# A change to a kernel

A Trainium2 kernel in raw Bass. Each change is traced through the code before it is run; then its result is given, and at the end why.

## The inputs

From the reference program:

~~~python
kernel_name = 'mk_adaln_d2_jaxref_r8_0af8b9'
~~~

The reference program's inputs, by name, type and shape:

~~~text
L0_attn_x: float32 [4, 1024, 128]
L0_attn_qkv_w: float32 [128, 384]
L0_attn_qkv_b: float32 [384]
L0_attn_out_w: float32 [128, 128]
L0_attn_out_b: float32 [128]
L0_attn_proj: float32 [16, 8, 64]
L0_ffn_Wr: float32 [128, 64]
L0_ffn_br: float32 [64]
L0_ffn_Wup: float32 [64, 128, 32]
L0_ffn_bup: float32 [64, 32]
L0_ffn_Wgate: float32 [64, 128, 32]
L0_ffn_bgate: float32 [64, 32]
L0_ffn_Wdown: float32 [64, 32, 128]
L0_ffn_bdown: float32 [64, 128]
L0_c: float32 [4, 128]
L0_wmod: float32 [128, 768]
L1_attn_W_qkv: float32 [384, 128]
L1_attn_W_out: float32 [128, 128]
L1_attn_b_out: float32 [128]
L1_ffn_w_gate: float32 [352, 128]
L1_ffn_w_up: float32 [352, 128]
L1_ffn_w_down: float32 [128, 352]
L1_c: float32 [4, 128]
L1_wmod: float32 [128, 768]
~~~

## The kernel

This version passes the check below. Parts that the changes do not touch are left out, as marked.

~~~python
from contextlib import ExitStack
import concourse.bass as bass
from concourse import mybir
F32 = mybir.dt.float32
F16 = mybir.dt.float16
BF16 = mybir.dt.bfloat16
U32 = mybir.dt.uint32
ALU = mybir.AluOpType
ACT = mybir.ActivationFunctionType
AX = mybir.AxisListType
ds = bass.ds
P = 128
NB = 4
L = 1024
T = NB * L
ST = 512
# ... lines 17 to 19 left out
E, HH = 64, 32
# ... lines 21 to 25 left out
FIRST = 1
I_FF = 352
NBLK = [128, 128, 96]
QW = 6 * P + I_FF
class Chain:
    def __init__(self, eng, sem, turn=None, per=0, first=0):
        self.eng, self.sem, self.turn, self.per, self.n, self.first = eng, sem, turn, per, 0, first
    def __call__(self, ins):
        self.n += 1
        ins.then_inc(self.sem, 1)
        base = 0 if self.turn is None else self.turn * self.per
        self.eng.wait_ge(self.sem, base + self.first + self.n)
    def end(self):
        assert self.turn is None or self.n == self.per, self.n
def split_mm(nc, out, w_hi, w_lo, x_hi, x_lo, start=True, stop=True):
    nc.tensor.matmul(out, w_hi, x_hi, start=start, stop=False)
    nc.tensor.matmul(out, w_lo, x_hi, start=False, stop=False)
    return nc.tensor.matmul(out, w_hi, x_lo, start=False, stop=stop)
def fp4_quant(nc, step, src, dst, n, w):
    nb = n // 16
# ... lines 46 to 69 stand in the diff
    out_t = out.rearrange("b (s p) d -> (b s) p d", p=P)
    ctx = ExitStack()
    with ctx:
        def sb(name, shape, dt=F32):
            return ctx.enter_context(nc.sbuf_tensor(name, shape, dt))
        def scoped(stage):
            taken = []
            def stand(dma=()):
                for h in taken:
                    nc.sync.sem_inc(h, 16 if h in dma else FIRST)
                nc.all_engine_barrier()
            def clear():
                nums = sorted(h.num for h in taken)
                runs = [n for n in nums if n - 1 not in nums]
                for first in runs:
                    last = next(n for n in nums if n >= first and n + 1 not in nums)
                    nc.gpsimd.sem_clear(range(first, last + 1))
                nc.all_engine_barrier()
            def sem(name):
                taken.append(stage.enter_context(nc.semaphore(name)))
                return taken[-1]
            stage.callback(clear)
            return sem, stand
        bank = [ctx.enter_context(nc.psum_tensor(f"bank{i}", [P, ST], F32)) for i in range(8)]
        XT = sb("XT", [P, T])
        Hhi, Hlo = sb("Hhi", [P, T], F16), sb("Hlo", [P, T], F16)
        ident = sb("ident", [P, P])
        mean_w = sb("mean_w", [P, P])
# ... lines 98 to 103 stand in the diff
        bv = sb("bv", [P, P])
        Wo0 = sb("Wo0", [P, P])
        causal = sb("causal", [P, 4, P])
        Wrs = [sb(f"Wrs{j}", [P, E], F16) for j in "hl"]
        brb = sb("brb", [P, E])
        RS = sb("RS", [P, T // 2])
        F2 = sb("F2", [P, T], F16)
        Wu = [sb(f"Wu{j}", [P, E * HH], F16) for j in "hl"]
        Wg = [sb(f"Wg{j}", [P, E * HH], F16) for j in "hl"]
        Wd = sb("Wd", [P, EBLK, P])
        bu, bg = sb("bu", [P, EBLK]), sb("bg", [P, EBLK])
        bd = [sb(f"bd{j}", [P, P], F16) for j in "hl"]
        spread = sb("spread", [P, EBLK, P], F16)
        ones16 = sb("ones16", [P, P], F16)
        ones32 = sb("ones32", [P, P])
        W1 = [sb(f"W1{j}", [P, 3 * P], F16) for j in "hl"]
        Wo1 = sb("Wo1", [P, P])
        wgT, wuT = sb("wgT", [P, I_FF]), sb("wuT", [P, I_FF])
        wdT = sb("wdT", [P, 3, P])
        with ExitStack() as tmp:
            sem, _ = scoped(tmp)
            def tb(name, shape, dt=F32):
                return tmp.enter_context(nc.sbuf_tensor(name, shape, dt))
            w0 = tb("w0", [P, 3 * P])
            wqkT = tb("wqkT", [P, 2 * P])
            projbd = tb("projbd", [P, NH * MF])
            bqk = tb("bqk", [P, 2])
            cT = tb("cT", [P, 2, NB])
            wm = tb("wm", [P, 2, 6 * P])
            bo = tb("bo", [P, 2])
            sgn, mag = tb("sgn", [P, 2, NB]), tb("mag", [P, 2, NB])
            wr_f, bd_f = tb("wr_f", [P, E]), tb("bd_f", [P, P])
# ... lines 136 to 142 stand in the diff
            s_const = sem("prep_const")
            s_load = sem("prep_load")
            s_ew = sem("prep_ew")
            s_l1 = sem("prep_l1")
            s_silu = sem("prep_silu")
            s_mod = sem("prep_mod")
            s_wqt, s_wqtd = sem("prep_wqt"), sem("prep_wqtd")
            s_wf, s_wfd = sem("prep_wf"), sem("prep_wfd")
            s_q4, s_tr, s_trd = sem("prep_q4"), sem("prep_tr"), sem("prep_trd")
            s_dve = sem("prep_dve")
# ... lines 153 to 157 left out
            with nc.allow_non_contiguous_dma("small transposed weights"), nc.Block() as block:
                @block.gpsimd
                def _(pool):
                    step = Chain(pool, s_const)
# ... lines 162 to 164 left out
                    step(nc.gpsimd.memset(ident[:], 1.0))
                    step(nc.gpsimd.affine_select(out=ident[:], in_=ident[:], compare_op=ALU.is_equal, fill=0.0,
# ... lines 167 to 181 left out
                def _(sp):
                    def load(which, s, dst, src):
                        sp.dma_start(dst, src).then_inc(s, 16)
# ... lines 185 to 199 left out
                    sp.wait_ge(s_zero, 2)
# ... lines 201 to 218 left out
                def _(act):
# ... lines 220 to 222 left out
                    nc.scalar.activation(cT[:], cT[:], ACT.Silu).then_inc(s_silu, 1)
                    for i in range(8):
                        act.wait_ge(s_xt[i % 2], i // 2 + 1)
                        nc.scalar.copy(XT[:, i * ST:(i + 1) * ST], bank[i % 2][:, :]).then_inc(s_xtd[i % 2], 1)
                @block.tensor
                def _(pe):
# ... lines 229 to 246 left out
                    for i in range(2):
                        for k in range(2):
                            nc.tensor.matmul(bank[4 + 2 * i + k][:, :], wqkT[:, i * P:(i + 1) * P],
                                             projbd[:, k * ST:(k + 1) * ST], start=True, stop=True).then_inc(s_wf, 1)
# ... lines 251 to 256 left out
                    for i in range(3):
                        nc.tensor.transpose(bank[4][:, i * P:(i + 1) * P], w1_f[:, i, :], ident[:])
                    nc.tensor.transpose(bank[4][:, 3 * P:4 * P], wo1_f[:], ident[:]).then_inc(s_tr, 1)
                    pe.wait_ge(s_q4, 1)
                    for k, n in enumerate(NBLK):
                        for i in range(2):
                            nc.tensor.transpose(bank[5 + i][:, k * P:k * P + n],
                                                wq_q[0:n, (3 * i + k) * P:(3 * i + k + 1) * P], ident[0:n, 0:n])
                        t = nc.tensor.transpose(bank[7][0:n, k * P:(k + 1) * P],
                                                wq_q[:, 6 * P + k * P:6 * P + k * P + n], ident[:])
                    t.then_inc(s_tr, 1)
                @block.vector
                def _(dve):
                    step = Chain(dve, s_dve)
                    dve.wait_ge(s_mod, 1)
                    step(nc.vector.tensor_copy(mod[:].rearrange("p l j b -> p (l j b)"), bank[2][:, 0:12 * NB]))
                    for j in (1, 4):
                        step(nc.vector.tensor_scalar(mod[:, :, j, :], mod[:, :, j, :], 1.0, None, ALU.add))
                    for j in (2, 5):
                        step(nc.vector.tensor_scalar(sgn[:], mod[:, :, j, :], 0.0, 2.0, ALU.is_ge, ALU.mult))
                        step(nc.vector.scalar_tensor_tensor(mag[:], mod[:, :, j, :], -1.0, mod[:, :, j, :], ALU.mult, ALU.max))
                        step(nc.vector.tensor_scalar(mag[:], mag[:], 0.25, None, ALU.max))
# ... lines 279 to 284 stand in the diff
                    for i in range(2):
                        for k in range(2):
                            hi, lo = (Wf[i][j][:, k * ST:(k + 1) * ST] for j in range(2))
                            step(nc.vector.tensor_scalar(hi, bank[4 + 2 * i + k][:, :], WS, None, ALU.mult))
                            step(nc.vector.scalar_tensor_tensor(lo, bank[4 + 2 * i + k][:, :], WS, hi, ALU.mult,
                                                                ALU.subtract))
                    nc.vector.tensor_scalar(bf[:].rearrange("p a b -> p (a b)"), bank[3][:, 0:16], WS, None,
                                            ALU.mult).then_inc(s_wfd, 1)
                    def split(hi, lo, src):
                        step(nc.vector.tensor_scalar(hi, src, WS, None, ALU.mult))
                        step(nc.vector.scalar_tensor_tensor(lo, src, WS, hi, ALU.mult, ALU.subtract))
                    split(Wv[0][:], Wv[1][:], w0[:, 2 * P:3 * P])
                    dve.wait_ge(s_l1, n_load[2])
                    fp4_quant(nc, step, wq_n[:], wq_q[:], QW, work).then_inc(s_q4, 1)
# ... lines 299 to 312 left out
        def layer_norm(tag, l, j0, h32=None):
            with ExitStack() as tmp:
                sem, stand = scoped(tmp)
                def tb(name, dt=F32):
                    return [tmp.enter_context(nc.sbuf_tensor(f"{tag}_{name}{j}", [P, ST], dt)) for j in range(2)]
                xc, sq, rs, xn, hf = tb("xc"), tb("sq"), tb("rs"), tb("xn"), tb("hf")
# ... lines 319 to 325 left out
                with nc.Block() as block:
# ... lines 327 to 338 left out
                    def _(act):
                        with act.Fori(0, NB) as b:
# ... lines 341 to 349 left out
                            for j in range(2):
# ... lines 351 to 353 left out
                                dst = hf[j][:] if h32 is None else h32[:, cols(b, j)]
                                act.nop(nofuse=True)
                                nc.scalar.activation(dst, xn[j][:], ACT.Identity, bias=mod[:, l, j0, ds(b, 1)],
                                                     scale=mod[:, l, j0 + 1, ds(b, 1)]).then_inc(s_h[j], 1)
                    @block.vector
                    def _(dve):
                        with dve.Fori(0, NB) as b:
                            for j in range(2):
                                dve.wait_ge(s_mean[j], FIRST + b + 1)
                                dve.wait_ge(s_xn[j], FIRST + b)
                                nc.vector.tensor_tensor(xc[j][:], XT[:, cols(b, j)], mean[j][:, :],
                                                        ALU.subtract).then_inc(s_xc[j], 1)
                            for j in range(2):
                                dve.wait_ge(s_rs[j], FIRST + b + 1)
                                nc.vector.tensor_tensor(xn[j][:], xc[j][:], rs[j][:], ALU.mult).then_inc(s_xn[j], 1)
                            if h32 is None:
                                for j in range(2):
# ... lines 371 to 373 left out
                                    nc.vector.tensor_tensor(Hlo[:, cols(b, j)], hf[j][:], Hhi[:, cols(b, j)],
                                                            ALU.subtract).then_inc(s_lo[j], 1)
        def causal_attention():
            with ExitStack() as tmp:
                sem, stand = scoped(tmp)
                def tb(name, shape):
                    return tmp.enter_context(nc.sbuf_tensor("att_" + name, shape, F32))
# ... lines 381 to 392 left out
                psF, psT, psA, psO, psS, psM = bank[0:2], bank[2], bank[3:5], bank[5], bank[6], bank[7]
# ... lines 394 to 396 left out
                s_m = [sem(f"att_m{i}") for i in range(2)]
                stand()
                with nc.Block() as block:
# ... lines 400 to 407 left out
                    def _(pe):
                        pe.wait_ge(s["preset"], FIRST + 4)
                        with pe.Fori(0, NB) as b:
# ... lines 411 to 420 left out
                            def post2(c):
                                pe.wait_ge(s["o2"], FIRST + b * 8 + c + 1)
                                nc.tensor.transpose(psM[:, 0:P], ck[:], ident[:]).then_inc(s["C"], 1)
                                free[0] = (s["cd"], b * 8 + c + 1)
                            def out_proj(sc):
                                take_psM()
                                nc.tensor.matmul(psM[:, :], Wo0[:], cT[:], start=True, stop=True).then_inc(s["Y"], 1)
                                free[0] = (s["yd"], b * 2 + sc + 1)
                            for c in range(NC):
                                sc, cc = c // 4, c % 4
                                own = slice(cc * P, cc * P + P)
                                if cc == 0:
# ... lines 433 to 450 left out
                                    pe.wait_ge(s["qa"], FIRST + b * 16 + sc * 8 + 8)
                                    pe.wait_ge(s["qd"], FIRST + b * 16 + sc * 8 + 8)
                                    pe.wait_ge(s["ka"], FIRST + b * 16 + sc * 8 + 8)
# ... lines 454 to 458 left out
                                def scores(f):
                                    use = b * 16 + c * 2 + f // 2
                                    pe.wait_ge(s_m[f % 2], FIRST + use)
# ... lines 462 to 473 left out
                                if c < NC - 1:
                                    pe.wait_ge(s["ktd"], FIRST + b * 16 + c * 2 + 2)
                                    pe.wait_ge(s["vd"], FIRST + b * 8 + sc * 4 + 4)
# ... lines 477 to 488 left out
                                pe.wait_ge(s["vd"], FIRST + b * 8 + sc * 4 + 4)
                                pe.wait_ge(s["Od"], FIRST + b * 8 + c)
                                for i in range(2):
                                    pe.wait_ge(s_m[i], FIRST + b * 16 + c * 2 + 2)
                                if c > 0:
                                    pe.wait_ge(s["Sv"], FIRST + b * 7 + c)
                                for gg in range(2):
                                    for half in range(2):
                                        g = 2 * gg + half
                                        for r in range(4):
                                            h, at = 8 * gg + 2 * r + half, psO[32 * r:32 * r + 32, g * P:(g + 1) * P]
# ... lines 500 to 502 left out
                                        if c > 0:
                                            for r in range(4):
                                                at = psO[32 * r:32 * r + 32, g * P:(g + 1) * P]
# ... lines 506 to 522 left out
                    def _(act):
                        with act.Fori(0, NB) as b:
                            def finish(c):
                                act.wait_ge(s["C"], FIRST + b * 8 + c + 1)
                                nc.scalar.copy(cT[:, (c % 4) * P:(c % 4 + 1) * P], psM[:, 0:P]).then_inc(s["cd"], 1)
                            def gated(sc):
                                act.wait_ge(s["Y"], FIRST + b * 2 + sc + 1)
                                act.wait_ge(s["xu"], FIRST + b * 2 + sc)
                                act.nop(nofuse=True)
                                nc.scalar.activation(yt[:], psM[:, :], ACT.Identity, bias=ga_bo[:, 0, ds(b, 1)],
                                                     scale=mod[:, 0, 2, ds(b, 1)]).then_inc(s["yd"], 1)
                            for c in range(NC):
                                sc = c // 4
# ... lines 536 to 544 left out
                                for n in range(2):
                                    act.wait_ge(s["kt"], FIRST + b * 16 + c * 2 + n + 1)
                                    nc.scalar.copy(kt[:, n * ST:(n + 1) * ST], psT[:, :]).then_inc(s["ktd"], 1)
# ... lines 548 to 550 left out
                                nc.scalar.copy(ob[:], psO[:, :]).then_inc(s["Od"], 1)
# ... lines 552 to 556 left out
                    def _(dve):
                        with dve.Fori(0, NB) as b:
                            def divide(c):
# ... lines 560 to 562 left out
                                nc.vector.tensor_scalar(den[:], res[:, :, HD], WS * WS * 1e-6, None,
                                                        ALU.add).then_inc(s["den"], 1)
# ... lines 565 to 570 left out
                            def add_x(sc):
                                cols = ds(b * L + sc * ST, ST)
                                dve.wait_ge(s["yd"], FIRST + b * 2 + sc + 1)
                                nc.vector.tensor_tensor(XT[:, cols], XT[:, cols], yt[:], ALU.add).then_inc(s["xu"], 1)
                            for c in range(NC):
                                sc = c // 4
                                if c % 4 == 0:
                                    for p in range(8):
                                        dve.wait_ge(s["f"], FIRST + b * 32 + sc * 16 + 2 * p + 1)
# ... lines 580 to 609 left out
        def router():
            with ExitStack() as tmp:
                sem, stand = scoped(tmp)
                def tb(name, shape):
                    return [tmp.enter_context(nc.sbuf_tensor(f"rt_{name}{j}", shape, F32)) for j in range(2)]
                lg, ex, pr = tb("lg", [P, 4, E]), tb("ex", [P, 4, E]), tb("pr", [P, 4, E])
                mx, sm, rc = tb("mx", [P, 4]), tb("sm", [P, 4]), tb("rc", [P, 4])
                s_r, s_lg, s_ex, s_pr, s_t, s_td = (
                    [sem(f"rt_{n}{j}") for j in range(2)] for n in ("r", "lg", "ex", "pr", "t", "td"))
                s_dve = sem("rt_dve")
                bc = lambda ap: ap.unsqueeze(2).to_broadcast([P, 4, E])
# ... lines 621 to 668 left out
        def route():
            W = T // 2
            with ExitStack() as tmp:
                sem, stand = scoped(tmp)
                def tb(name, shape, dt=F32):
                    return tmp.enter_context(nc.sbuf_tensor("so_" + name, shape, dt))
# ... lines 675 to 694 left out
                s_pc, s_dve, s_top = sem("so_pc"), sem("so_dve"), sem("so_top")
# ... lines 696 to 701 left out
                with nc.allow_low_precision("counts up to 2048, exact in float16"), nc.Block() as block:
# ... lines 703 to 726 left out
                    def _(sp):
# ... lines 728 to 733 left out
                        for part, src in ((0, fhi), (1, flo)):
                            sp.wait_ge(s_f, part + 1)
                            for half in range(2):
                                dst = F2[E * part:E * part + E, :].rearrange("p (c a t) -> p c a t", a=2, t=P)
                                sp.dma_start(dst[:, :, half, :], src[E * half:E * half + E, :].rearrange(
                                    "p (c t) -> p c t", t=P)).then_inc(s_f2, 16)
                        sp.wait_ge(s_f2, 64)
# ... lines 741 to 758 left out
                    def _(dve):
                        step = Chain(dve, s_dve)
                        cur, at = RS, 1
                        def exchange(size, flip):
                            nonlocal cur, at
                            at = 1 - at
# ... lines 765 to 767 left out
                            first, second = a[:, :, 0:m], a[:, :, m:size]
# ... lines 769 to 787 left out
                        cur, at = key[1], 1
# ... lines 789 to 796 left out
                        with dve.Fori(0, ROUNDS) as r:
# ... lines 798 to 801 left out
                            nc.vector.tensor_reduce(cnt[:], cmp_[:], AX.X, ALU.add).then_inc(s_cnt, 1)
# ... lines 803 to 819 left out
                        nc.vector.tensor_tensor(sel[:], pre[:], gt[:], ALU.add).then_inc(s_sel, 1)
# ... lines 821 to 849 left out
                        nc.vector.scalar_tensor_tensor(flo[:], other[:], FS, fhi[:], ALU.mult,
                                                       ALU.subtract).then_inc(s_f, 1)
        def experts():
            with ExitStack() as tmp:
                sem, stand = scoped(tmp)
                def tb(name):
                    return [tmp.enter_context(nc.sbuf_tensor(f"ex_{name}{j}", [P, ST], F32)) for j in range(2)]
                u, pg, hh = tb("u"), tb("pg"), tb("hh")
                rec, y = tb("rec"), tb("y")
                psU, psG, psW, psY, psD = bank[0:2], bank[2:4], bank[4:6], bank[6], bank[7]
                s_U, s_in, s_u, s_g, s_hh, s_dn = (
                    [sem(f"ex_{n}{j}") for j in range(2)] for n in ("U", "in", "u", "g", "hh", "dn"))
                s_D, s_dd, s_rec, s_Y, s_y, s_x = (sem("ex_" + n) for n in ("D", "dd", "rec", "Y", "y", "x"))
                stand()
                with nc.Block() as block:
# ... lines 865 to 907 left out
                    def _(dve):
                        with dve.Fori(0, NB) as b:
                            for j in range(2):
                                n = b * 2 + j
                                cols = ds(b * L + j * ST, ST)
                                for k in range(EBLK):
# ... lines 914 to 916 left out
                                    nc.vector.scalar_tensor_tensor(pg[q][:], psG[q][:, :], bg[:, k:k + 1], u[q][:],
                                                                   ALU.add, ALU.mult).then_inc(s_g[q], 1)
# ... lines 919 to 930 left out
                                nc.vector.tensor_tensor(y[0][:], psY[:, :], rec[1][:], ALU.mult).then_inc(s_y, 1)
                                dve.wait_ge(s_y, FIRST + n + 1)
                                nc.vector.scalar_tensor_tensor(XT[:, cols], y[0][:], mod[:, 0, 5, ds(b, 1)],
                                                               XT[:, cols], ALU.mult, ALU.add).then_inc(s_x, 1)
        def linear_attention():
            EPS = 1e-6
            with ExitStack() as tmp:
                sem, stand = scoped(tmp)
                def tb(name, shape):
                    return tmp.enter_context(nc.sbuf_tensor("la_" + name, shape, F32))
# ... lines 941 to 944 left out
                dn, rc = tb("dn", [P, ST]), tb("rc", [P, ST])
                at = [tb(f"at{i}", [P, ST]) for i in range(2)]
                ot = [tb(f"ot{i}", [P, ST]) for i in range(2)]
# ... lines 948 to 950 left out
                s_one, s_kvd, s_nd, s_dn, s_at, s_o, s_ot = (
                    sem("la_" + n) for n in ("one", "kvd", "nd", "dn", "at", "o", "ot"))
                stand()
                with nc.Block() as block:
# ... lines 955 to 959 left out
                    def _(pe):
                        pe.wait_ge(s_one, FIRST + 2)
                        with pe.Fori(0, NB) as b:
# ... lines 963 to 986 left out
                            for j in range(2):
# ... lines 988 to 993 left out
                                nc.tensor.matmul(psO[:, :], Wo1[:], at[j][:], start=True, stop=True).then_inc(s_o, 1)
                    @block.scalar
                    def _(act):
                        with act.Fori(0, NB) as b:
                            for c in range(NC):
# ... lines 999 to 1001 left out
                                nc.scalar.copy(vt[i][:, 0:P], psKV[i][:, P:2 * P]).then_inc(s_v[i], 1)
                            for j in range(2):
# ... lines 1004 to 1006 left out
                                nc.scalar.activation(ot[j][:], psO[:, :], ACT.Identity, bias=ga_bo[:, 1, ds(b, 1)],
                                                     scale=mod[:, 1, 2, ds(b, 1)]).then_inc(s_ot, 1)
                    @block.vector
                    def _(dve):
                        with dve.Fori(0, NB) as b:
                            for j in range(2):
                                dve.wait_ge(s_q[j], FIRST + b + 1)
                                nc.vector.tensor_scalar(qT[:, j * ST:(j + 1) * ST], psQ[j][:, :], 0.0, WS * EPS,
                                                        ALU.max, ALU.add).then_inc(s_qd[j], 1)
                            for c in range(NC):
# ... lines 1017 to 1019 left out
                                nc.vector.tensor_scalar(kt[i][:], psKV[i][:, 0:P], 0.0, WS * EPS, ALU.max,
                                                        ALU.add).then_inc(s_k[i], 1)
# ... lines 1022 to 1024 left out
                            for j in range(2):
                                n = b * 2 + j
                                dve.wait_ge(s_nd, FIRST + n + 1)
                                nc.vector.tensor_scalar(dn[:], psD[:, :], WS * WS * EPS, WS, ALU.add,
                                                        ALU.mult).then_inc(s_dn, 1)
                                dve.wait_ge(s_dn, FIRST + n * 2 + 1)
                                nc.vector.reciprocal(rc[:], dn[:]).then_inc(s_dn, 1)
                                dve.wait_ge(s_dn, FIRST + n * 2 + 2)
                                nc.vector.tensor_tensor(at[j][:], psN[:, :], rc[:], ALU.mult).then_inc(s_at, 1)
                            for j in range(2):
                                cols = ds(b * L + j * ST, ST)
# ... lines 1036 to 1160 stand in the diff
        router()
        route()
        experts()
        layer_norm("ln2", 1, 0)
        linear_attention()
        H32 = sb("H32", [P, T])
        layer_norm("ln3", 1, 3, H32)
        fp4_network()
_INS = ['L0_attn_x', 'L0_attn_qkv_w', 'L0_attn_qkv_b', 'L0_attn_out_w', 'L0_attn_out_b', 'L0_attn_proj',
        'L0_ffn_Wr', 'L0_ffn_br', 'L0_ffn_Wup', 'L0_ffn_bup', 'L0_ffn_Wgate', 'L0_ffn_bgate', 'L0_ffn_Wdown',
        'L0_ffn_bdown', 'L0_c', 'L0_wmod', 'L1_attn_W_qkv', 'L1_attn_W_out', 'L1_attn_b_out', 'L1_ffn_w_gate',
        'L1_ffn_w_up', 'L1_ffn_w_down', 'L1_c', 'L1_wmod']
_OUTS = [((NB, L, P), 'float32')]
def kernel(**inputs):
# ... lines 1175 to 1180 left out
    for name in _INS:
        a = _np.ascontiguousarray(inputs[name])
        arrays[f"in_{name}_dram"] = a
        args.append(nc.dram_tensor(f"in_{name}_dram", a.shape, _mybir.dt.from_np(a.dtype), kind="ExternalInput").ap())
    for i, (shape, dtype) in enumerate(_OUTS):
# ... lines 1186 to 1190 left out
~~~

## The check

Each version is built for the chip and then run in the instruction-level simulator with its race detector on. The run must end, and the outputs must be finite and agree with the reference within bounds. A version can fail by a data race, a semaphore race, a deadlock, NaN or inf, wrong values, a read of memory that it has not written, or a refusal by the build. The simulator fills memory that was never written with NaN and refuses most reads of bytes that still belong to an earlier tile.

## Change 1, to the kernel above

~~~diff
--- before.py
+++ after.py
@@ -46,24 +46,18 @@
     blocks = lambda ap: ap.rearrange("p (b k) -> p b k", k=16)
     sc, rc = w["sc"][:, 0:nb], w["rc"][:, 0:nb]
     bc = lambda ap: ap.unsqueeze(2).to_broadcast([P, nb, 16])
-    xn, ab, q, r = w["xn"][:, 0:n], w["ab"][:, 0:n], w["q"][:, 0:n], w["r"][:, 0:n]
+    xn, m = w["xn"][:, 0:n], w["m"][:, 0:n]
     step(nc.vector.tensor_reduce(sc, blocks(src), AX.X, ALU.max, apply_absolute_value=True))
     step(nc.vector.tensor_scalar(sc, sc, 1.0 / 6.0, 1e-12, ALU.mult, ALU.max))
     step(nc.vector.reciprocal(rc, sc))
+    step(nc.vector.tensor_scalar(rc, rc, 1.0 - 2.0 ** -24, None, ALU.mult))
     step(nc.vector.tensor_tensor(blocks(xn), blocks(src), bc(rc), ALU.mult))
-    step(nc.vector.tensor_scalar(ab.bitcast(U32), xn.bitcast(U32), 0x7FFFFFFF, None, ALU.bitwise_and))
-    step(nc.vector.tensor_scalar(q, ab, 5.0, 2.0, ALU.is_gt, ALU.mult))
-    step(nc.vector.scalar_tensor_tensor(q, ab, 3.5, q, ALU.is_gt, ALU.add))
-    step(nc.vector.scalar_tensor_tensor(q, ab, 2.5, q, ALU.is_gt, ALU.add))
-    step(nc.vector.tensor_scalar(r, ab, 1.75, None, ALU.is_gt))
-    step(nc.vector.scalar_tensor_tensor(r, ab, 1.25, r, ALU.is_gt, ALU.add))
-    step(nc.vector.scalar_tensor_tensor(r, ab, 0.75, r, ALU.is_gt, ALU.add))
-    step(nc.vector.scalar_tensor_tensor(r, ab, 0.25, r, ALU.is_gt, ALU.add))
-    step(nc.vector.scalar_tensor_tensor(q, r, 0.5, q, ALU.mult, ALU.add))
-    step(nc.vector.scalar_tensor_tensor(q.bitcast(U32), xn.bitcast(U32), 0x80000000, q.bitcast(U32),
-                                        ALU.bitwise_and, ALU.bitwise_or))
-    return nc.vector.tensor_tensor(blocks(dst), blocks(q), bc(sc), ALU.mult)
-FP4_STEPS = 14
+    step(nc.vector.tensor_scalar(m.bitcast(U32), xn.bitcast(U32), 0x7F800000, None, ALU.bitwise_and))
+    step(nc.vector.tensor_scalar(m, m, 1.0, 1.5 * 2.0 ** 22, ALU.max, ALU.mult))
+    step(nc.vector.tensor_tensor(xn, xn, m, ALU.add))
+    step(nc.vector.tensor_tensor(xn, xn, m, ALU.subtract))
+    return nc.vector.tensor_tensor(blocks(dst), blocks(xn), bc(sc), ALU.mult)
+FP4_STEPS = 9
 def program(nc, x, qkv_w, qkv_b, out_w, out_b, proj, Wr, br, Wup, bup, Wgate, bgate, Wdown, bdown,
             c0, wmod0, W_qkv1, W_out1, b_out1, w_gate, w_up, w_down, c1, wmod1, out):
     x_t = x.rearrange("b (s p) d -> (b s) p d", p=P)
@@ -98,6 +92,7 @@
         eps_ln = sb("eps_ln", [P, 1])
         mod = sb("mod", [P, 2, 6, NB])
         ga_bo = sb("ga_bo", [P, 2, NB])
+        gb_tile = sb("gb_tile", [P, NB, L // ST])
         Wf = [[sb(f"Wf{i}{j}", [P, NH * MF], F16) for j in "hl"] for i in "qk"]
         Wv = [sb(f"Wv{j}", [P, P], F16) for j in "hl"]
         bf = sb("bf", [P, 8, 2])
@@ -136,7 +131,7 @@
             wu_f, wg_f = tb("wu_f", [P, E * HH]), tb("wg_f", [P, E * HH])
             w1_f, wo1_f = tb("w1_f", [P, 3, P]), tb("wo1_f", [P, P])
             wq_n, wq_q = tb("wq_n", [P, QW]), tb("wq_q", [P, QW])
-            work = {k: tb("prep_" + k, [P, QW]) for k in ("xn", "ab", "q", "r")}
+            work = {k: tb("prep_" + k, [P, QW]) for k in ("xn", "m")}
             work |= {k: tb("prep_" + k, [P, QW // 16]) for k in ("sc", "rc")}
             xin = tb("xin", [P, 8, 4, P])
             s_zero = sem("prep_zero")
@@ -279,6 +274,7 @@
                         step(nc.vector.scalar_tensor_tensor(mod[:, :, j, :], sgn[:], 1.0, mag[:], ALU.subtract, ALU.mult))
                     for l in range(2):
                         step(nc.vector.tensor_scalar(ga_bo[:, l, :], mod[:, l, 2, :], bo[:, l:l + 1], None, ALU.mult))
+                    step(nc.vector.tensor_copy(gb_tile[:], mod[:, 1, 5, :].unsqueeze(2).to_broadcast([P, NB, L // ST])))
                     dve.wait_ge(s_wqt, 1)
                     nc.vector.tensor_copy(wqkT[:], bank[3][:, 0:2 * P]).then_inc(s_wqtd, 1)
                     dve.wait_ge(s_wf, 5)
@@ -1036,125 +1032,197 @@
                                 dve.wait_ge(s_ot, FIRST + b * 2 + j + 1)
                                 nc.vector.tensor_tensor(XT[:, cols], XT[:, cols], ot[j][:], ALU.add).then_inc(s_xu[j], 1)
         def fp4_network():
-            CH = 4
+            CH = ST // P
+            NT = T // ST
             with ExitStack() as tmp:
                 sem, stand = scoped(tmp)
                 def tb(name, shape, dt=F32):
-                    return [tmp.enter_context(nc.sbuf_tensor(f"ff_{name}{j}", shape, dt)) for j in range(2)]
+                    return tmp.enter_context(nc.sbuf_tensor("ff_" + name, shape, dt))
                 hs, xq, xqT = tb("hs", [P, ST]), tb("xq", [P, ST]), tb("xqT", [P, ST])
-                sg, hh, hq = tb("sg", [P, I_FF]), tb("hh", [P, CH * I_FF]), tb("hq", [P, CH * I_FF])
+                sg = [tb(f"sg{i}", [P, I_FF]) for i in range(2)]
+                hh, hq = tb("hh", [P, CH * I_FF]), tb("hq", [P, CH * I_FF])
                 hqT, xo, ot = tb("hqT", [P, 3, ST]), tb("xo", [P, ST]), tb("ot", [P, CH, P])
-                work = {k: tmp.enter_context(nc.sbuf_tensor("ff_" + k, [P, CH * I_FF], F32)) for k in
-                        ("xn", "ab", "q", "r")}
-                work |= {k: tmp.enter_context(nc.sbuf_tensor("ff_" + k, [P, CH * I_FF // 16], F32)) for k in
-                         ("sc", "rc")}
-                s_hs, s_T1, s_xq, s_T2, s_e2, s_T3, s_hq, s_e3, s_Y, s_xo, s_T4, s_e4, s_out, s_mul = (
-                    [sem(f"ff_{n}{j}") for j in range(2)] for n in
-                    ("hs", "T1", "xq", "T2", "e2", "T3", "hq", "e3", "Y", "xo", "T4", "e4", "out", "mul"))
-                s_GU, s_sg, s_m, s_dve = sem("ff_GU"), sem("ff_sg"), sem("ff_m"), sem("ff_dve")
-                stand(dma=s_out)
+                work = {k: tb(k, [P, CH * I_FF]) for k in ("xn", "m")}
+                work |= {k: tb(k, [P, CH * I_FF // 16]) for k in ("sc", "rc")}
+                psH, psX, psT, psY = bank[0], bank[1], bank[6], bank[7]
+                psG, psU = (bank[2], bank[4]), (bank[3], bank[5])
+                s_hs, s_T1, s_xq, s_T2, s_e2, s_GU, s_sg, s_m, s_T3, s_e3, s_hq, s_Y, s_xo, s_T4, s_e4, s_out, s_dve = (
+                    sem("ff_" + n) for n in ("hs", "T1", "xq", "T2", "e2", "GU", "sg", "m", "T3", "e3", "hq", "Y", "xo",
+                                             "T4", "e4", "out", "dve"))
+                def upto(eng, s, n):
+                    if not isinstance(n, int) or n > 0:
+                        eng.wait_ge(s, FIRST + n)
+                def turns(eng, prologue, turn):
+                    prologue()
+                    turn(0, True, True, False)
+                    with eng.Fori(0, NT - 3) as r:
+                        turn(r + 1, True, True, True)
+                    turn(NT - 2, True, False, True)
+                    turn(NT - 1, False, False, True)
+                stand(dma=(s_out,))
                 with nc.Block() as block:
                     @block.tensor
                     def _(pe):
-                        with pe.Fori(0, NB) as b:
-                            for j in range(2):
-                                pe.wait_ge(s_hs[j], FIRST + b + 1)
-                                pe.wait_ge(s_e4[j], FIRST + b)
+                        def by_token(t):
+                            upto(pe, s_hs, t + 1)
+                            upto(pe, s_xq, t)
+                            for c in range(CH):
+                                m = nc.tensor.transpose(psH[:, c * P:(c + 1) * P], hs[:, c * P:(c + 1) * P], ident[:])
+                            m.then_inc(s_T1, 1)
+                        def quantised_back(t):
+                            upto(pe, s_xq, t + 1)
+                            upto(pe, s_e4, t - 2)
+                            for c in range(CH):
+                                m = nc.tensor.transpose(psX[:, c * P:(c + 1) * P], xq[:, c * P:(c + 1) * P], ident[:])
+                            m.then_inc(s_T2, 1)
+                        def gate_up(t, c):
+                            upto(pe, s_e2, t + 1)
+                            upto(pe, s_m, t * CH + c - 1)
+                            x_c = xqT[:, c * P:(c + 1) * P]
+                            nc.tensor.matmul(psG[c % 2][:, 0:I_FF], x_c, wgT[:], start=True, stop=True)
+                            nc.tensor.matmul(psU[c % 2][:, 0:I_FF], x_c, wuT[:], start=True, stop=True).then_inc(s_GU, 1)
+                        def hidden_back(t):
+                            upto(pe, s_hq, t + 1)
+                            for k, n in enumerate(NBLK):
+                                upto(pe, s_e3, t * 3 + k)
                                 for c in range(CH):
-                                    t = nc.tensor.transpose(bank[j][:, c * P:(c + 1) * P], hs[j][:, c * P:(c + 1) * P],
-                                                            ident[:])
-                                t.then_inc(s_T1[j], 1)
-                            for j in range(2):
-                                pe.wait_ge(s_xq[j], FIRST + b + 1)
-                                for c in range(CH):
-                                    t = nc.tensor.transpose(bank[j][:, c * P:(c + 1) * P], xq[j][:, c * P:(c + 1) * P],
-                                                            ident[:])
-                                t.then_inc(s_T2[j], 1)
-                                pe.wait_ge(s_e2[j], FIRST + b + 1)
-                                for c in range(CH):
-                                    n = b * 8 + j * 4 + c
-                                    pe.wait_ge(s_m, FIRST + n)
-                                    nc.tensor.matmul(bank[2][:, 0:I_FF], xqT[j][:, c * P:(c + 1) * P], wgT[:],
-                                                     start=True, stop=True)
-                                    nc.tensor.matmul(bank[3][:, 0:I_FF], xqT[j][:, c * P:(c + 1) * P], wuT[:],
-                                                     start=True, stop=True).then_inc(s_GU, 1)
-                            for j in range(2):
-                                pe.wait_ge(s_hq[j], FIRST + b + 1)
-                                if j == 1:
-                                    pe.wait_ge(s_e3[0], FIRST + b * 3 + 3)
-                                for k, n in enumerate(NBLK):
-                                    for c in range(CH):
-                                        at = c * I_FF + k * P
-                                        t = nc.tensor.transpose(bank[4 + k][0:n, c * P:(c + 1) * P],
-                                                                hq[j][:, at:at + n], ident[:])
-                                    t.then_inc(s_T3[j], 1)
-                                pe.wait_ge(s_e3[j], FIRST + b * 3 + 3)
-                                if j == 1:
-                                    pe.wait_ge(s_xo[0], FIRST + b + 1)
-                                for k, n in enumerate(NBLK):
-                                    m = nc.tensor.matmul(bank[7][:, :], wdT[0:n, k, :], hqT[j][0:n, k, :],
-                                                         start=k == 0, stop=k == 2)
-                                m.then_inc(s_Y[j], 1)
-                            for j in range(2):
-                                pe.wait_ge(s_xo[j], FIRST + b + 1)
-                                for c in range(CH):
-                                    t = nc.tensor.transpose(bank[j][:, c * P:(c + 1) * P], xo[j][:, c * P:(c + 1) * P],
-                                                            ident[:])
-                                t.then_inc(s_T4[j], 1)
+                                    at = c * I_FF + k * P
+                                    m = nc.tensor.transpose(psT[0:n, c * P:(c + 1) * P], hq[:, at:at + n], ident[:])
+                                m.then_inc(s_T3, 1)
+                        def down(t):
+                            upto(pe, s_e3, t * 3 + 3)
+                            upto(pe, s_xo, t)
+                            for k, n in enumerate(NBLK):
+                                m = nc.tensor.matmul(psY[:, :], wdT[0:n, k, :], hqT[0:n, k, :], start=k == 0, stop=k == 2)
+                            m.then_inc(s_Y, 1)
+                        def out_by_token(t):
+                            upto(pe, s_xo, t + 1)
+                            for c in range(CH):
+                                m = nc.tensor.transpose(psX[:, c * P:(c + 1) * P], xo[:, c * P:(c + 1) * P], ident[:])
+                            m.then_inc(s_T4, 1)
+                        def prologue():
+                            by_token(0)
+                            by_token(1)
+                            quantised_back(0)
+                            for c in range(CH):
+                                gate_up(0, c)
+                        def turn(t, ahead1, ahead2, behind):
+                            if ahead2:
+                                by_token(t + 2)
+                            if ahead1:
+                                quantised_back(t + 1)
+                                gate_up(t + 1, 0)
+                                gate_up(t + 1, 1)
+                            hidden_back(t)
+                            if ahead1:
+                                gate_up(t + 1, 2)
+                                gate_up(t + 1, 3)
+                            down(t)
+                            if behind:
+                                out_by_token(t - 1)
+                        turns(pe, prologue, turn)
+                        out_by_token(NT - 1)
                     @block.scalar
                     def _(act):
-                        with act.Fori(0, NB) as b:
-                            for j in range(2):
-                                act.wait_ge(s_T1[j], FIRST + b)
-                                act.nop(nofuse=True)
-                                nc.scalar.copy(hs[j][:], H32[:, ds(b * L + j * ST, ST)]).then_inc(s_hs[j], 1)
-                            for j in range(2):
-                                act.wait_ge(s_T2[j], FIRST + b + 1)
-                                nc.scalar.copy(xqT[j][:], bank[j][:, :]).then_inc(s_e2[j], 1)
-                                for c in range(CH):
-                                    n = b * 8 + j * 4 + c
-                                    act.wait_ge(s_GU, FIRST + n + 1)
-                                    nc.scalar.activation(sg[c % 2][:], bank[2][:, 0:I_FF], ACT.Silu).then_inc(s_sg, 1)
-                            for j in range(2):
-                                for k, n in enumerate(NBLK):
-                                    act.wait_ge(s_T3[j], FIRST + b * 3 + k + 1)
-                                    nc.scalar.copy(hqT[j][0:n, k, :], bank[4 + k][0:n, :]).then_inc(s_e3[j], 1)
-                            for j in range(2):
-                                act.wait_ge(s_T4[j], FIRST + b + 1)
-                                act.wait_ge(s_out[j], 16 + b * 16)
-                                nc.scalar.copy(ot[j][:].rearrange("p c d -> p (c d)"), bank[j][:, :]).then_inc(s_e4[j], 1)
+                        def take_h(t):
+                            upto(act, s_T1, t)
+                            act.nop(nofuse=True)
+                            nc.scalar.copy(hs[:], H32[:, ds(t * ST, ST)]).then_inc(s_hs, 1)
+                        def take_x(t):
+                            upto(act, s_T2, t + 1)
+                            upto(act, s_GU, t * CH)
+                            nc.scalar.copy(xqT[:], psX[:, :]).then_inc(s_e2, 1)
+                        def silu(t, c):
+                            upto(act, s_GU, t * CH + c + 1)
+                            upto(act, s_m, t * CH + c - 1)
+                            nc.scalar.activation(sg[c % 2][:], psG[c % 2][:, 0:I_FF], ACT.Silu).then_inc(s_sg, 1)
+                        def take_hidden(t):
+                            upto(act, s_Y, t)
+                            for k, n in enumerate(NBLK):
+                                upto(act, s_T3, t * 3 + k + 1)
+                                nc.scalar.copy(hqT[0:n, k, :], psT[0:n, :]).then_inc(s_e3, 1)
+                        def take_out(t):
+                            upto(act, s_T4, t + 1)
+                            act.wait_ge(s_out, 16 + t * 16)
+                            nc.scalar.copy(ot[:].rearrange("p c d -> p (c d)"), psX[:, :]).then_inc(s_e4, 1)
+                        def prologue():
+                            take_h(0)
+                            take_h(1)
+                            take_x(0)
+                            for c in range(CH):
+                                silu(0, c)
+                        def turn(t, ahead1, ahead2, behind):
+                            if ahead2:
+                                take_h(t + 2)
+                            if ahead1:
+                                take_x(t + 1)
+                                silu(t + 1, 0)
+                                silu(t + 1, 1)
+                            take_hidden(t)
+                            if ahead1:
+                                silu(t + 1, 2)
+                                silu(t + 1, 3)
+                            if behind:
+                                take_out(t - 1)
+                        turns(act, prologue, turn)
+                        take_out(NT - 1)
                     @block.vector
                     def _(dve):
-                        with dve.Fori(0, NB) as b:
-                            step = Chain(dve, s_dve, b, 4 * FP4_STEPS, FIRST)
-                            for j in range(2):
-                                dve.wait_ge(s_T1[j], FIRST + b + 1)
-                                fp4_quant(nc, step, bank[j][:, :], xq[j][:], ST, work).then_inc(s_xq[j], 1)
-                                dve.wait_ge(s_xq[j], FIRST + b + 1)
-                            for j in range(2):
-                                for c in range(CH):
-                                    n = b * 8 + j * 4 + c
-                                    dve.wait_ge(s_sg, FIRST + n + 1)
-                                    nc.vector.tensor_tensor(hh[j][:, c * I_FF:(c + 1) * I_FF], sg[c % 2][:],
-                                                            bank[3][:, 0:I_FF], ALU.mult).then_inc(s_m, 1)
-                                dve.wait_ge(s_m, FIRST + b * 8 + j * 4 + 4)
-                                fp4_quant(nc, step, hh[j][:], hq[j][:], CH * I_FF, work).then_inc(s_hq[j], 1)
-                                dve.wait_ge(s_hq[j], FIRST + b + 1)
-                            for j in range(2):
-                                dve.wait_ge(s_Y[j], FIRST + b + 1)
-                                nc.vector.scalar_tensor_tensor(xo[j][:], bank[7][:, :], mod[:, 1, 5, ds(b, 1)],
-                                                               XT[:, ds(b * L + j * ST, ST)], ALU.mult,
-                                                               ALU.add).then_inc(s_xo[j], 1)
+                        step = Chain(dve, s_dve, first=FIRST)
+                        gate = gb_tile[:].rearrange("p b j -> p (b j)")
+                        def quantise_x(t):
+                            upto(dve, s_T1, t + 1)
+                            upto(dve, s_T2, t)
+                            fp4_quant(nc, step, psH[:, :], xq[:], ST, work).then_inc(s_xq, 1)
+                            upto(dve, s_xq, t + 1)
+                        def gated(t, c):
+                            upto(dve, s_sg, t * CH + c + 1)
+                            nc.vector.tensor_tensor(hh[:, c * I_FF:(c + 1) * I_FF], sg[c % 2][:],
+                                                    psU[c % 2][:, 0:I_FF], ALU.mult).then_inc(s_m, 1)
+                        def quantise_hidden(t):
+                            upto(dve, s_m, t * CH + CH)
+                            upto(dve, s_T3, t * 3)
+                            fp4_quant(nc, step, hh[:], hq[:], CH * I_FF, work).then_inc(s_hq, 1)
+                            upto(dve, s_hq, t + 1)
+                        def add_x(t):
+                            upto(dve, s_Y, t + 1)
+                            upto(dve, s_T4, t)
+                            nc.vector.scalar_tensor_tensor(xo[:], psY[:, :], gate[:, ds(t, 1)], XT[:, ds(t * ST, ST)],
+                                                           ALU.mult, ALU.add).then_inc(s_xo, 1)
+                        def prologue():
+                            quantise_x(0)
+                            quantise_x(1)
+                            for c in range(CH):
+                                gated(0, c)
+                        def turn(t, ahead1, ahead2, behind):
+                            quantise_hidden(t)
+                            if ahead1:
+                                gated(t + 1, 0)
+                                gated(t + 1, 1)
+                            if ahead2:
+                                quantise_x(t + 2)
+                            if behind:
+                                add_x(t - 1)
+                            if ahead1:
+                                gated(t + 1, 2)
+                                gated(t + 1, 3)
+                        prologue()
+                        turn(0, True, True, False)
+                        before = step.n
+                        with dve.Fori(0, NT - 3) as r:
+                            step = Chain(dve, s_dve, r, 2 * FP4_STEPS, FIRST + before)
+                            turn(r + 1, True, True, True)
                             step.end()
+                        step = Chain(dve, s_dve, first=FIRST + before + (NT - 3) * 2 * FP4_STEPS)
+                        turn(NT - 2, True, False, True)
+                        turn(NT - 1, False, False, True)
+                        add_x(NT - 1)
                     @block.sync
                     def _(sp):
-                        with sp.Fori(0, NB) as b:
-                            for j in range(2):
-                                sp.wait_ge(s_e4[j], FIRST + b + 1)
-                                sp.dma_start(out_t[ds(b * 8 + j * 4, 4)].rearrange("c p d -> p c d"),
-                                             ot[j][:]).then_inc(s_out[j], 16)
-                        for j in range(2):
-                            sp.wait_ge(s_out[j], 16 + NB * 16)
+                        with sp.Fori(0, NT) as t:
+                            sp.wait_ge(s_e4, FIRST + t + 1)
+                            sp.dma_start(out_t[ds(t * CH, CH)].rearrange("c p d -> p c d"), ot[:]).then_inc(s_out, 16)
+                        sp.wait_ge(s_out, 16 + NT * 16)
         layer_norm("ln0", 0, 0)
         causal_attention()
         layer_norm("ln1", 0, 3)
~~~

### Trace

1. The hunks in order.
 - `fp4_quant`: threshold comparisons become a scaled reciprocal plus a magic-number add and subtract. It uses `xn`, `m`, `sc`, `rc`, and `FP4_STEPS` goes 14 → 9.
 - `gb_tile` [P, 4, 2] F32 is added to the outer scope (32 bytes).
 - Prep `work` drops from four wide tensors to two.
 - One `tensor_copy` into `gb_tile` is added in prep.
 - `fp4_network`: single buffers except `sg`; `psH`=bank 0, `psX`=bank 1, `psG`=banks 2/4, `psU`=banks 3/5, `psT`=bank 6, `psY`=bank 7. There are 17 semaphores, and a software pipeline over `NT` = 4096/512 = 8 tiles with a prologue, turn 0, five looped turns (1..5), then turns 6 and 7.

2. Arithmetic of the quantiser. `m` keeps the exponent bits, is raised to at least 1, and is multiplied by 1.5·2^22. For |xn| < 2 the sum lies in [2^22, 2^23), where the spacing is 0.5. For 2..4 the spacing is 1, and for 4..8 it is 2. That is the grid 0, .5, 1, 1.5, 2, 3, 4, 6. Are ties right? The old code used `is_gt`, so ties went down; a plain 3.5 would go to the even 4. The factor 1 − 2^-24 lowers `rc` by one ulp, so 3.5 lands just below and gives 3. The largest magnitude is about 6, which rounds to 6. A lost sign on zero changes no value. The VectorE page of the Trainium skill gives FP32 compute, which this trick needs. It closes.

3. Step count: reduce, scale, reciprocal, `rc` scale, `xn`, mask, max/mult, add, subtract = 9 `step` calls. This equals `FP4_STEPS`. Each in-place step waits for the one before.

4. `gb_tile`. `mod[:, 1, 5, :]` is [P, 4], broadcast to [P, 4, 2]. Its write follows the j = 5 steps, each waited by `Chain`. Flattened index b·2+j equals tile t, since L/ST = 2. The write precedes the stage end, whose `clear` has a barrier. Growth is 32 bytes outside prep; prep shrinks by 2·1120·4 = 8960 bytes and `fp4_network` roughly halves. No space question remains.

5. `s_dve` values. Prologue: two `quantise_x`, 18 steps. Turn 0: hidden plus `quantise_x(2)`, 18 more, so `before` = 36. Looped turns: 18 each, and `step.end()` checks 18. The tail base is FIRST+36+5·18 = FIRST+126, and turns 6 and 7 add 9 each. The counts agree.

6. `hs` and `psH`. `take_h(t)` waits `s_T1` ≥ FIRST+t, so the transposes of t−1 have read `hs`. `by_token(t)` waits `s_xq` ≥ FIRST+t, so `quantise_x(t-1)` has finished with bank 0. For t=2: `s_xq` ≥ 3, met after `quantise_x(1)`. `quantise_x(t)` waits `s_T2` ≥ FIRST+t for `xq`. `quantise_x(1)` needs `quantised_back(0)`, which PE issues after `by_token(1)`, itself needing `s_xq` ≥ 2 and `s_hs` ≥ 3. There is no cycle.

7. Gate/up. `gate_up(t, c)` waits `s_m` ≥ FIRST+4t+c−1, the product two chunks back, which itself waited for that chunk's `silu`. Banks 2..5 are free then. `silu` carries the same wait for `sg[c % 2]`. `take_x(t)` waits `s_GU` ≥ FIRST+4t before rewriting `xqT`. `hh` is rewritten only after `upto(dve, s_hq, t + 1)`.

8. Hidden path. Bank 6 is reused per k with `upto(pe, s_e3, t * 3 + k)`. `take_hidden(t)` waits `s_Y` ≥ FIRST+t for `hqT`. `down(t)` waits `s_xo` ≥ FIRST+t for bank 7. `hq` is guarded by `s_T3` ≥ FIRST+3t. In middle turn 3, PE needs `s_xo` ≥ 4 from `add_x(2)`. DVE reaches that after hidden(3), gated(4,0..1) and `quantise_x(5)`, all fed by earlier PE work of the same turn. No deadlock appears.

9. Bank 1, `psX`, is shared by `quantised_back` and `out_by_token`; ACT reads it in `take_x` and `take_out`. Is each rewrite held until the previous read ends? In turn t ≥ 2, `quantised_back(t+1)` follows `out_by_token(t-2)` and has `upto(pe, s_e4, t - 2)` with argument t+1, so `s_e4` ≥ FIRST+t−1: `take_out(t-2)` is done. Then `out_by_token(t-1)` follows `gate_up(t+1, 0)`, whose `s_e2` ≥ FIRST+t+2 shows `take_x(t+1)` done. Turns 0 to 6 close.

10. Turn 7 has `ahead1` False, so neither `quantised_back` nor `gate_up` runs, and the two waits just named go with them. PE runs `hidden_back(7)`, `down(7)`, `out_by_token(6)`. The previous use of bank 1 is `out_by_token(5)`, read by `take_out(5)`. `hidden_back(7)` at k=1 waits `s_e3` ≥ FIRST+22, which comes from `take_hidden(7)` k=0, issued on ACT after `take_out(5)`. The PSUM page of the Trainium skill calls the ScalarE queue strict FIFO, so this rewrite is ordered through the queue.

11. After turn 7 PE runs `out_by_token(NT - 1)`. Its only wait is `upto(pe, s_xo, t + 1)`, `s_xo` ≥ FIRST+8 = 9. PE's preceding instructions are the transposes of `out_by_token(6)` into the same bank, which raise `s_T4` to FIRST+7. The reader of those is `take_out(6)`: `s_T4` ≥ 8, then `act.wait_ge(s_out, 16 + t * 16)` = 112, then the copy of `psX[:, :]`, raising `s_e4`.
 Does `s_xo` = 9 carry that read? It comes from `add_x(7)`, which waits `s_Y` ≥ FIRST+8 and `s_T4` ≥ FIRST+7. `s_Y` came from `down(7)`, before `out_by_token(6)`; `s_T4` is PE's own increment. DVE waits on no `s_e4` and on nothing ACT issues after `take_hidden(7)`. So nothing orders ACT's read of tile 6 in bank 1 against PE's write of tile 7 into bank 1.

12. How the timing falls: ACT also waits for the DMA of tile 5, which was issued only after `take_out(5)`, and the DMA page puts a roughly 2 µs fixed cost on it. DVE needs one [P, 512] operation. PE may therefore overwrite the bank before or during the copy. `xo` itself is guarded by `s_T4`, and `ot` by `s_out`; only the bank is open.

13. Remaining place: SP waits `s_e4` ≥ FIRST+t+1 and ends on `s_out` ≥ 16+128. Each increment of `s_out` is awaited before the next DMA can be issued, since `take_out(t)` waits for it. There is no semaphore race.

14. Ranking: one fault stands, the missing order on bank 1 between `take_out(6)` and `out_by_token(7)` in the drained tail. It is independent of schedule as an ordering gap, and a race detector should report it before any output comparison. Wrong values in tile 6 would be its consequence. The forecast is a data race on PSUM.

Verdict before the run: it fails with a data race (chance of passing: 5 in 100).

### Result

The version failed with a data race.

~~~text
PsumBankConflict: PSUM bank conflict (core 0): PE WRITE(bank1) and the earlier Activation READ(bank1) both use PSUM bank 1, partitions 0-31, and nothing orders them: the earlier instruction is Activation instruction #664 and engine PE is only synchronized with Activation instructions through #663.
Prior Instruction I-5355 : ACT TensorCopy wait:S[ff_out]>=112 out=[dt.float32@ff_ot_set:[[512, 128], [1, 512]]] in=[dt.float32@bank1_set:[[512, 128], [1, 512]]]  update:S[ff_e4]++1
Current Instruction I-5201 :  PE Matmult wait:S[ff_xo]>=9 out=[dt.float32@bank1_set:[[512, 128], [1, 128]]] in=[dt.float32@ident_set:[[128, 128], [1, 128]], dt.float32@ff_xo_set:[[512, 128], [1, 128]]] start_tensor_calc=True stop_tensor_calc=True is_transpose=True tile_size=(128, 128) tile_position=(0, 0) 
~~~

## Trying a fix

Step 11 found it: Activation #664 is `take_out(6)`, waiting `ff_out` >= 112 and reading bank 1, while the PE transpose behind `ff_xo` >= 9 is `out_by_token(7)`. PE is synchronized only through #663. `out_by_token(t)` must itself wait until `take_out(t - 1)` has ended.

~~~diff
--- before.py
+++ after.py
@@ -1097,4 +1097,5 @@
                             m.then_inc(s_Y, 1)
                         def out_by_token(t):
+                            upto(pe, s_e4, t)
                             upto(pe, s_xo, t + 1)
                             for c in range(CH):
~~~

Tile 7 now waits for `s_e4` >= 8, which `take_out(6)` supplies. That copy needs only tile 6's transposes, already issued, and tile 5's DMA, so no cycle forms. In turns 2 to 6 the wait repeats a value that `quantised_back` already awaited; turn 1 meets the preset, and turn 7 makes the queue order explicit. Later `s_e4` increments follow the wait. The remaining risk is wrong quantiser values, which the first failure could have hidden. Chance of passing: 92 in 100.

The patched version passed the check.

The pass confirms that the added wait orders the last rewrite of bank 1, and that nothing hidden behind the first error fails the check; it is no run on a chip. This cures the fault. It gives up any overlap of tile 7's final transposes with the copy in `take_out(6)`. In the looped turns the same line adds no order, and at turn 7 it states what the ACT queue already gave.

## Why change 1 failed

A wait on `s_xo` proves that DVE has finished, not that ACT has read the bank; before PE rewrites what ACT reads, PE needs a wait or a barrier that carries that read, for example through the read's own increment or that of a later compute instruction or drain in the same ACT queue (a nop alone does not serve). Before the change each `bank[j]` took the T4 transposes once per turn, and `pe.wait_ge(s_e4[j], FIRST + b)` stood before its next rewrite.

A chip is exposed too. By the PSUM page of the Trainium skill, a TensorE write and a ScalarE read at once on one bank and quadrant raise `PSUM_COLLISION` and mostly return wrong data; if the write lands first, tile 6's output is replaced by tile 7's (not run).

The trace in hindsight. The forecast was right, and step 11 decided it; step 10's queue order holds as well. One side remark is false: step 8 says "all fed by earlier PE work of the same turn", but `quantise_hidden(3)` uses products of `gate_up(3, c)`, and all four of those are issued in turn 2. Its conclusion of no deadlock is unharmed. The patched version, which differs only by the added wait, passed, and so settles for the simulator the doubts on the quantiser's values, the `s_dve` counts and deadlock. Step 12's timing was an estimate that the ordering finding did not need.

To carry over. When a software pipeline lets two producers share a PSUM bank, trace the peeled last turns: for each rewrite of the bank, name the wait that carries the last read, and check that it is not inside a block that the tail skips.
